# A change to a kernel

A Trainium2 kernel in raw Bass. Each change is traced through the code before it is run; then its result is given, and at the end why.

## The inputs

From the reference program:

~~~python
kernel_name = 'mk_recurrent_d1_jaxref_r8_c84225'
_drawn_inputs = setup_inputs
def setup_inputs(seed: int=0):
    np.random.seed(seed)
    _w = jnp.asarray
    def _L0_attn_setup():
        import jax, jax.numpy as jnp
        import numpy as np
        H = 16
        EPS = 1e-12
        def _l2norm(t):
            n = jnp.sqrt(jnp.sum(t * t, axis=-1, keepdims=True))
            return t / jnp.maximum(n, EPS)
        key = jax.random.key(seed)
        ks = jax.random.split(key, 7)
        B, L, D = (2, 256, 128)
        s = 0.02
        return {'x': jax.random.normal(ks[0], (B, L, D), dtype=jnp.float32), 'Wq': jax.random.normal(ks[1], (D, D), dtype=jnp.float32) * s, 'Wk': jax.random.normal(ks[2], (D, D), dtype=jnp.float32) * s, 'Wv': jax.random.normal(ks[3], (D, D), dtype=jnp.float32) * s, 'Wo': jax.random.normal(ks[4], (D, D), dtype=jnp.float32) * s, 'Wb': jax.random.normal(ks[5], (D, H), dtype=jnp.float32) * s, 'bb': jnp.zeros((H,), dtype=jnp.float32)}
    _L0_attn_in = _L0_attn_setup()
    def _L0_ffn_setup():
        import jax, jax.numpy as jnp
        import numpy as np
        B, S, D, F, E = (8, 128, 128, 512, 8)
        EPS = 1e-05
        key = jax.random.key(seed)
        ks = jax.random.split(key, 4)
        s = 0.02
        return {'input_features': jax.random.normal(ks[0], (B, S, D), jnp.float32), 'centroids': jax.random.normal(ks[1], (E, D), jnp.float32) * 0.1, 'ln_g': jnp.ones((E, D), jnp.float32), 'ln_b': jnp.zeros((E, D), jnp.float32), 'w1': jax.random.normal(ks[2], (E, D, F), jnp.float32) * s, 'b1': jnp.zeros((E, F), jnp.float32), 'w2': jax.random.normal(ks[3], (E, F, D), jnp.float32) * s, 'b2': jnp.zeros((E, D), jnp.float32)}
    _L0_ffn_in = _L0_ffn_setup()
    _d = {'L0_attn_x': _L0_attn_in['x'], 'L0_attn_Wq': _L0_attn_in['Wq'], 'L0_attn_Wk': _L0_attn_in['Wk'], 'L0_attn_Wv': _L0_attn_in['Wv'], 'L0_attn_Wo': _L0_attn_in['Wo'], 'L0_attn_Wb': _L0_attn_in['Wb'], 'L0_attn_bb': _L0_attn_in['bb'], 'L0_ffn_centroids': _L0_ffn_in['centroids'], 'L0_ffn_ln_g': _L0_ffn_in['ln_g'], 'L0_ffn_ln_b': _L0_ffn_in['ln_b'], 'L0_ffn_w1': _L0_ffn_in['w1'], 'L0_ffn_b1': _L0_ffn_in['b1'], 'L0_ffn_w2': _L0_ffn_in['w2'], 'L0_ffn_b2': _L0_ffn_in['b2']}
    _x0 = _d['L0_attn_x']
    _d['L0_attn_x'] = jax.random.normal(jax.random.fold_in(jax.random.key(seed), 1), (8, 512, 128), dtype=_x0.dtype)
    del _x0
    return _d
def setup_inputs(seed=0):
    import zlib
    import numpy as np
    out = dict(_drawn_inputs(seed))
    spreads = {'L0_attn_bb': (0.0, 0.746),
     'L0_ffn_ln_g': (1.0, 0.6),
     'L0_ffn_ln_b': (0.0, 0.8),
     'L0_ffn_b1': (0.0, 0.8),
     'L0_ffn_b2': (0.0, 0.586)}
    factors = {'L0_attn_Wb': 5.661, 'L0_ffn_centroids': 3.4, 'L0_ffn_w1': 6.354, 'L0_ffn_w2': 4.988}
    for name, (base, spread) in spreads.items():
        noise = np.random.default_rng([zlib.crc32(name.encode()), seed]).standard_normal(out[name].shape)
        drawn = base * np.exp(spread * noise) if base else spread * noise
        out[name] = jnp.asarray(drawn.astype(out[name].dtype))
    for name, factor in factors.items():
        out[name] = (out[name] * factor).astype(out[name].dtype)
    return out
~~~

## The kernel

This version passes the check below. Parts that the changes do not touch are left out, as marked.

~~~python
from contextlib import ExitStack
import concourse.bass as bass
from concourse import mybir
F32 = mybir.dt.float32
BF16 = mybir.dt.bfloat16
I32 = mybir.dt.int32
ALU = mybir.AluOpType
ACT = mybir.ActivationFunctionType
AX = mybir.AxisListType
P = 128
D = 128
H, DH = 16, 8
SEQS, SEQ = 8, 512
NT = SEQS * SEQ // P
TPS = SEQ // P
E, F = 8, 512
FC = F // P
TOKENS = NT * P
SLOTS = NT + E - 1
LEAD = 3
ALL = SLOTS + LEAD
KVW = DH * H * DH
BANK = 512
CQ, CK, CV, CB, CA = 0, D, 2 * D, 3 * D, 3 * D + H
PW = CA + E
RX, RALPHA, RSC1, RSH1, RSC2, RSH2, RS = 0, D, D + 1, D + 2, D + 3, D + 4, D + 5
HALF_ROW = RS
RW = 2 * HALF_ROW
LN_EPS = 1e-5
NORM_EPS2 = 1e-24
NOWHERE = 8192.0
RB = 3
RG = 12
EARLY = 6
FIRST = 3
def build(nc, x, wq, wk, wv, wo, wb, bb, cent, ln_g, ln_b, w1, b1, w2, b2, out):
    rows_dram = nc.dram_tensor("token_rows", (TOKENS, RW), F32).ap()
    first_dram = nc.dram_tensor("token_rows_first_units", (TOKENS, HALF_ROW), F32).ap()
# ... lines 39 to 41 left out
    with ctx:
        def sb(name, shape, dt=F32):
            return ctx.enter_context(nc.sbuf_tensor(name, shape, dt))
        def sem(name):
            return ctx.enter_context(nc.semaphore(name))
        row = sb("row", [P, NT, RW])
        proj = sb("proj", [P, NT, PW])
        wcat = sb("wcat", [D, PW])
        wo_sb = sb("wo_sb", [D, D])
        small = sb("small", [3 * E, D])
        gb = sb("gb", [D, 2 * E])
        bb_bc = sb("bb_bc", [P, H])
        w1_sb = sb("w1_sb", [D, E, F])
        w2_sb = sb("w2_sb", [P, E, FC, D])
        b1_bc = sb("b1_bc", [P, E, F])
        b2_bc = sb("b2_bc", [P, E, D])
        col = sb("col", [P, D])
        colhead = sb("colhead", [P, H, DH])
        pidx = sb("pidx", [P, 1])
# ... lines 61 to 68 left out
        ident = sb("ident", [P, P])
        tri = sb("tri", [P, P])
        before = sb("before", [P, P], BF16)
# ... lines 72 to 100 left out
        nothing = sb("nothing", [P, ALL])
# ... lines 102 to 106 left out
        scmp = sb("scmp", [1, ALL, E - 1])
        sexp = sb("sexp", [1, ALL])
        sexp_i = sb("sexp_i", [1, ALL], I32)
        WORK = max(RB * (2 * F + 5 * D), NT * (3 * H + 2 * E + P // 2 + 3 * ALL // 2))
        work = sb("work", [P, WORK])
        used = [0]
        def part(words):
            used[0] += words
            assert used[0] <= WORK
            return work[:, used[0] - words:used[0]]
# ... lines 117 to 127 left out
        rg = proj
        used[0] = 0
        xl, xlT, y, sg, o = (part(RB * D).rearrange("p (r c) -> p r c", r=RB) for _ in range(5))
        h = part(RB * F).rearrange("p (r f) -> p r f", r=RB)
        hT = part(RB * F).rearrange("p (r c t) -> p r c t", r=RB, c=FC)
        xn = proj[:, RG:2 * RG, 0:D]
        u = kv[:, 0, 0:RB * D].rearrange("p (r c) -> p r c", r=RB)
        bank = ctx.enter_context(nc.psum_tensor("bank", [P, 8, BANK], F32))
        prefix = bank[:, 0:4, :].rearrange("p (i a) c -> p i (a c)", i=2)
        small_ps = bank[:, 6, 0:3 * E]
        ranks_ps = bank[:, 6, 0:(NT + 1) * E]
        rank_ps, total_ps = ranks_ps[:, 0:NT * E], ranks_ps[:, NT * E:]
        inv_ps = bank[:, 7, 0:2 * ALL]
        st_ps = bank[:, 4, 0:D]
        qT_ps = bank[:, 5, 0:P]
        aT_ps = bank[:, 6, 0:P]
        s_ps = bank[:, 7, 0:D]
        h_ps = [bank[:, i, :] for i in (0, 1, 2)]
        hT_ps = [bank[:, i, :] for i in (3, 4, 6)]
        xlT_ps = bank[:, 5, 0:P]
        y_ps = bank[:, 7, 0:D]
        names = """w_in small_in bb_in wo_in ffn_in iota_ok const_ok small_T small_ok dv
            st1_ok var1_ok sqrt1_ok scale1_ok xs_ok xs_act_ok st2_ok xT_ps_ok xT_ok pj_ps_ok pj_ok sq_ok
            sum_ok ss_ok ln2_ok logit_ok lnk_ok lnq_ok r2_ok sig_ok mx_ok alpha_ok pl bvs_ok q_scale_ok scalars_ok
            oh_ok rank_ok digits_ok valid_ok oneh_ok apart_ok ohb_ok inv_ok inv_read idx_ok
            bv_ok qn_ok kv_ok pre_ok m_ok red_ok qk_ok qT_ps_ok qT_ok st_ps_ok st_ok aT_ps_ok aT_ok s_ps_ok s_ok rows_x_out rows_out
            xn_ok xl_ok xlT_ps_ok xlT_ok h_ps_ok h_ok hT_ps_ok hT_ok y_ps_ok y1_ok z_ok u_ok sg_ok y2_ok o_ok o_free"""
        S = {n: sem(n) for n in names.split()}
        (w_in, small_in, bb_in, wo_in, ffn_in, iota_ok, const_ok, small_T, small_ok, dv,
         st1_ok, var1_ok, sqrt1_ok, scale1_ok, xs_ok, xs_act_ok, st2_ok, xT_ps_ok, xT_ok, pj_ps_ok, pj_ok, sq_ok,
         sum_ok, ss_ok, ln2_ok, logit_ok, lnk_ok, lnq_ok, r2_ok, sig_ok, mx_ok, alpha_ok, pl, bvs_ok, q_scale_ok, scalars_ok,
         oh_ok, rank_ok, digits_ok, valid_ok, oneh_ok, apart_ok, ohb_ok, inv_ok, inv_read, idx_ok,
         bv_ok, qn_ok, kv_ok, pre_ok, m_ok, red_ok, qk_ok, qT_ps_ok, qT_ok, st_ps_ok, st_ok, aT_ps_ok, aT_ok, s_ps_ok,
         s_ok, rows_x_out, rows_out,
         xn_ok, xl_ok, xlT_ps_ok, xlT_ok, h_ps_ok, h_ok, hT_ps_ok, hT_ok, y_ps_ok, y1_ok, z_ok, u_ok, sg_ok, y2_ok,
         o_ok, o_free) = S.values()
        x_in = [sem(f"x_in{i}") for i in range(SEQS // 2)]
        gath = [sem(f"gath{i}") for i in range(RG)]
        scat = [sem(f"scat{i}") for i in range(RB)]
        def real(s):
            return not isinstance(s, int) or 0 <= s < SLOTS
        def ahead(eng, *values):
            return [v if isinstance(v, int) else eng.snap(v) for v in values]
        def slot_steps(eng, step, keep, ahead_by):
            known = {}
            def expert_of(s, k):
                if k not in known:
                    at = sexp_i[0:1, s:s + 1] if isinstance(s, int) else sexp_i[0:1, bass.ds(s, 1)]
                    known[k] = eng.value_load(at, min_val=0, max_val=E - 1)
                return known[k]
            for s in range(FIRST):
                step(s, s, 0, expert_of)
            carried = {k: eng.alloc_register(f"expert_{k}") for k in range(FIRST - keep, FIRST + ahead_by)}
            for k, reg in carried.items():
                eng.reg_mov(reg, expert_of(k, k))
            with eng.Fori(0, (SLOTS - FIRST) // RG) as it:
                known.clear()
                for k, reg in carried.items():
                    known[k] = eng.snap(reg, min_val=0, max_val=E - 1)
                for k in range(FIRST, FIRST + RG):
                    step(it * RG + k, k, it, expert_of)
                for k, reg in carried.items():
                    eng.reg_mov(reg, expert_of(it * RG + k + RG, k + RG))
            known.clear()
            for k, reg in carried.items():
                known[SLOTS - FIRST + k] = eng.snap(reg, min_val=0, max_val=E - 1)
            for s in range(SLOTS, SLOTS + FIRST):
                step(s, s, 0, expert_of)
# ... lines 196 to 198 left out
        def _(sp):
            for i in range(SEQS // 2):
                two = slice(i * 2 * TPS, (i + 1) * 2 * TPS)
                sp.dma_start(row[:, two, RX:RX + D], xt[:, two, :]).then_inc(x_in[i], 16)
            sp.dma_start(bb_bc[:, :], bb.partition_broadcast(P)).then_inc(bb_in, 16)
            sp.wait_ge(w_in, 64)
            sp.dma_start(wo_sb[:, :], wo).then_inc(wo_in, 16)
            sp.dma_start(w1_sb[:, :, :], w1.rearrange("e d f -> d e f")).then_inc(ffn_in, 16)
            sp.dma_start(w2_sb[:, :, :, :], w2.rearrange("e (c p) d -> p e c d", p=P)).then_inc(ffn_in, 16)
            sp.dma_start(b1_bc[:, :, :], b1.partition_broadcast(P)).then_inc(ffn_in, 16)
            sp.dma_start(b2_bc[:, :, :], b2.partition_broadcast(P)).then_inc(ffn_in, 16)
            sp.wait_ge(alpha_ok, 1)
            sp.wait_ge(scalars_ok, 1)
            sp.dma_start(first_dram.rearrange("(n p) c -> p n c", p=P), row[:, :, 0:RS]).then_inc(rows_x_out, 16)
            with sp.Fori(0, SEQS) as b:
                sp.wait_ge(s_ok, b * TPS + TPS)
                sp.dma_start(rows_dram[bass.ds(b * SEQ, SEQ), :].rearrange("(j p) c -> p j c", p=P),
                             row[:, bass.ds(b * TPS, TPS), :]).then_inc(rows_out, 16)
        @block.gpsimd
        def _(pool):
            g = nc.gpsimd
            def iota(ap, pattern, base=0, per_partition=0):
                return g.iota(ap, pattern, base=base, channel_multiplier=per_partition, allow_small_or_imprecise_dtypes=True)
# ... lines 222 to 228 left out
            iota(tileno[:, :], [[1, NT]])
            iota(slotno[:, :], [[1, ALL]]).then_inc(iota_ok, 1)
            def squares(b, i, width):
                pool.wait_ge(pj_ok, b * TPS + TPS + TPS)
                pool.wait_ge(sum_ok, b + 1)
                p4 = proj[:, bass.ds(b * TPS, TPS), CQ:CQ + width]
                g.tensor_tensor(sq[i][:, :, 0:width], p4, p4, ALU.mult).then_inc(sq_ok, 1)
# ... lines 236 to 250 left out
            def scale_values(b):
                v4 = proj[:, bass.ds(b * TPS, TPS), CV:CV + D].rearrange("p j (h e) -> p j h e", e=DH)
                g.tensor_tensor(v4, v4, rnorm[:, bass.ds(b * TPS, TPS), 1, :].unsqueeze(3).to_broadcast([P, TPS, H, DH]),
                                ALU.mult).then_inc(bv_ok, 1)
            def norm_queries(b):
                q4 = proj[:, bass.ds(b * TPS, TPS), CQ:CQ + D].rearrange("p j (h d) -> p j h d", d=DH)
                g.tensor_tensor(q4, q4, rnorm[:, bass.ds(b * TPS, TPS), 0, :].unsqueeze(3).to_broadcast([P, TPS, H, DH]),
                                ALU.mult).then_inc(qn_ok, 1)
# ... lines 259 to 286 left out
            def gather(s, to, source, index):
                g.indirect_dma_start(rg[:, s % RG, to], None, source[:, :],
                                     bass.IndirectOffsetOnAxis(ap=index[:, s:s + 1], axis=0)).then_inc(gath[s % RG], 16)
            def write(s):
                if s >= 2:
                    pool.wait_ge(scat[(s - 2) % RB], 16 * ((s - 2) // RB) + 16)
                    pool.sem_inc(o_free, 1)
                pool.wait_ge(o_ok, s + 1)
                g.indirect_dma_start(out_rows[:, :], bass.IndirectOffsetOnAxis(ap=sidx[:, s:s + 1], axis=0),
                                     o[:, s % RB, :], None, bounds_check=TOKENS - 1,
                                     oob_is_err=False).then_inc(scat[s % RB], 16)
            for s in range(EARLY):
                gather(s, slice(0, RS), first_dram, gidx)
            pool.wait_ge(rows_out, 16 * SEQS)
            for s in range(EARLY):
                gather(EARLY + s, slice(0, RW), rows_dram, gidx)
                pool.wait_ge(gath[s], 16)
                gather(s, slice(RS, RW), units_dram, uidx)
                if s >= 3:
# ... lines 306 to 313 left out
            for r in range(RB):
                pool.wait_ge(scat[r], 16 * ((SLOTS - r + RB - 1) // RB))
        @block.scalar
        def _(act):
            a = nc.scalar
            act.dma_start(small[0:E, :], cent).then_inc(small_in, 16)
            act.dma_start(small[E:2 * E, :], ln_g).then_inc(small_in, 16)
            act.dma_start(small[2 * E:3 * E, :], ln_b).then_inc(small_in, 16)
            act.dma_start(wcat[:, CQ:CQ + D], wq).then_inc(w_in, 16)
            act.dma_start(wcat[:, CK:CK + D], wk).then_inc(w_in, 16)
            act.dma_start(wcat[:, CV:CV + D], wv).then_inc(w_in, 16)
            act.dma_start(wcat[:, CB:CB + H], wb).then_inc(w_in, 16)
            act.preload_act_table_set("natural_log_exp_and_others")
            act.wait_ge(small_T, 1)
            a.copy(wcat[:, CA:CA + E], small_ps[:, 0:E])
            a.copy(gb[:, :], small_ps[:, E:3 * E]).then_inc(small_ok, 1)
            def rough_scale_1(i):
                n = halves[i]
                act.wait_ge(var1_ok, i + 1)
                a.activation(tmp[:, n], var1[:, n], ACT.Ln).then_inc(sqrt1_ok, 1)
                act.wait_ge(sqrt1_ok, 2 * i + 1)
                a.activation(row[:, n, RSC1], tmp[:, n], ACT.Exp, scale=-0.5).then_inc(sqrt1_ok, 1)
# ... lines 336 to 338 left out
            def xn_of(b, i, j):
                r = row[:, bass.ds(b * TPS + j, 1), :].rearrange("p o c -> p (o c)")
                a.activation(xs[i][:, j, :], r[:, RX:RX + D], ACT.Identity, bias=r[:, RSH1:RSH1 + 1],
                             scale=r[:, RSC1:RSC1 + 1]).then_inc(xs_act_ok, 1)
            def out_xT(c, j):
                act.wait_ge(xT_ps_ok, c)
                a.copy(xT[:, j % 2, :], bank[:, 4 + j % 2, 0:P]).then_inc(xT_ok, 1)
            def sequence(b, i, more_xn, more_xT):
                n = b * TPS
# ... lines 348 to 350 left out
                for j in range(TPS):
# ... lines 352 to 357 left out
                    act.wait_ge(pj_ps_ok, c[j])
                    a.copy(proj[:, bass.ds(n + j, 1), :], bank[:, j:j + 1, 0:PW]).then_inc(pj_ok, 1)
                    if j == 1 and isinstance(b, int) and b == 0:
                        rough_scale_1(1)
# ... lines 362 to 385 left out
            def out_s(n, c, r):
                act.wait_ge(s_ps_ok, c)
                a.copy(row[:, bass.ds(n, 1), RS:RS + D], s_ps.unsqueeze(1)).then_inc(s_ok, 1)
            def out_aT(c, r):
                act.wait_ge(aT_ps_ok, c)
                a.copy(aT[:, r, :], aT_ps).then_inc(aT_ok, 1)
            def stage(n, j):
                a.copy(qk[:, j % 2:j % 2 + 1, :], proj[:, bass.ds(n, 1), CQ:CQ + 2 * D]).then_inc(qk_ok, 1)
            def partition_one_hot(n):
                if not isinstance(n, int) or n:
                    act.wait_ge(ohb_ok, n)
                a.activation(apart, col[:, :], ACT.Square, bias=pb[:, bass.ds(n, 1)], scale=-1.0).then_inc(apart_ok, 1)
                act.wait_ge(apart_ok, n + 1)
                a.activation(ohb[:, bass.ds(n, 1), :].rearrange("p o c -> p (o c)"), apart, ACT.Relu, bias=1.0,
                             scale=-1.0).then_inc(ohb_ok, 1)
            def tiles(b, first, last):
                at = range(0 if first else -1, TPS)
                c = dict(zip(at, ahead(act, *(b * TPS + j for j in at))))
                g = ahead(act, *(b * (TPS - 1) + j for j in range(TPS)))
                for j in range(TPS):
                    n = b * TPS + j
                    if j:
                        act.wait_ge(qT_ps_ok, g[j])
                        a.copy(qT[:, j % 2, :], qT_ps).then_inc(qT_ok, 1)
                    if j >= 2 or not first:
                        out_s(n - 2, c[j - 1], j % 2)
                    if j >= 1 or not first:
                        out_aT(c[j], (j - 1) % 2)
                    if j == 0 and first:
                        act.wait_ge(st_ps_ok, 1)
                    if j < 2 or not last:
                        if j == 2:
                            act.wait_ge(qn_ok, b + 2)
                        stage(n + 2, j)
                    if j == 1 and first:
                        act.wait_ge(valid_ok, 1)
                        a.activation(oha[:, 2, :, :], oha[:, 0, :, :], ACT.Copy, scale=pplus[:, 0:1]).then_inc(oneh_ok, 1)
                    if first and j >= 2:
                        partition_one_hot(j - 2)
                    elif not first and not last:
                        at = 2 + (b - 1) * (TPS + 1) + j + (j > 2)
                        partition_one_hot(at)
                        if j == 2:
                            partition_one_hot(at + 1)
# ... lines 430 to 439 left out
            act.wait_ge(idx_ok, 1)
            def layernorm_1(s, k, rounds):
                r, n = k % RG, rounds + k // RG
                split = r < EARLY and not (isinstance(n, int) and n == 0)
                act.wait_ge(gath[r], n * 16 + 16 + (16 if split else 0))
                rows = rg[:, r, :]
                a.activation(xn[:, r, :], rows[:, RX:RX + D], ACT.Identity, bias=rows[:, RSH1:RSH1 + 1],
                             scale=rows[:, RSC1:RSC1 + 1]).then_inc(xn_ok, 1)
            def layernorm_2(s, k):
                act.wait_ge(xn_ok, s + 1)
                rows = rg[:, k % RG, :]
                a.activation(xl[:, k % RB, :], xn[:, k % RG, :], ACT.Identity, bias=rows[:, RSH2:RSH2 + 1],
                             scale=rows[:, RSC2:RSC2 + 1]).then_inc(xl_ok, 1)
            def gain_and_shift(s, k, e):
                act.wait_ge(xlT_ps_ok, s + 1)
                a.activation(xlT[:, k % RB, :], xlT_ps, ACT.Identity, bias=gb[:, bass.ds(e + E, 1)],
                             scale=gb[:, bass.ds(e, 1)]).then_inc(xlT_ok, 1)
            for s in range(3):
                layernorm_1(s, s, 0)
                if s < 2:
                    layernorm_2(s, s)
            gain_and_shift(0, 0, act.value_load(sexp_i[0:1, 0:1], min_val=0, max_val=E - 1))
            def step(s, k, rounds, expert_of):
                if real(s):
                    layernorm_2(s + 2, k + 2)
                    layernorm_1(s + 3, k + 3, rounds)
                if real(s - 3):
                    act.wait_ge(z_ok, s - 2)
                    a.activation(sg[:, k % RB, :], y[:, k % RB, :], ACT.Sigmoid).then_inc(sg_ok, 1)
                if real(s):
                    gain_and_shift(s + 1, k + 1, expert_of(s + 1, k + 1))
                    expert_of(s + 2, k + 2)
                if real(s - 1):
                    act.wait_ge(hT_ps_ok, s)
                    a.activation(hT[:, (k - 1) % RB, :, :].rearrange("p c t -> p (c t)"), hT_ps[(k - 1) % RB],
                                 ACT.Relu).then_inc(hT_ok, 1)
            slot_steps(act, step, 0, 2)
        @block.tensor
        def _(pe):
            t = nc.tensor
            pe.wait_ge(const_ok, 1)
            pe.wait_ge(small_in, 48)
            t.transpose(small_ps, small[:, :], ident[0:3 * E, 0:3 * E]).then_inc(small_T, 1)
            pe.wait_ge(small_ok, 1)
            pe.wait_ge(w_in, 64)
            def turn_xn(i, j):
                t.transpose(bank[:, 4 + j % 2, 0:P], xs[i][:, j, :], ident[:, :]).then_inc(xT_ps_ok, 1)
            def sequence(b, i, more):
                n = b * TPS
                c = ahead(pe, *(n + j + 1 for j in range(TPS)))
                a2, a3, s2 = ahead(pe, 2 * b + 1, 2 * b + 2, b + 2)
                for j in range(TPS):
# ... lines 492 to 501 left out
                    pe.wait_ge(pj_ok, c[j])
                    t.matmul(bank[:, j, 0:PW], xT[:, j % 2, :], wcat[:, :], start=True, stop=True).then_inc(pj_ps_ok, 1)
            pe.wait_ge(xs_ok, 1)
            turn_xn(0, 0)
# ... lines 506 to 513 left out
            for back in range(1, NT + 1):
                last = t.matmul(ranks_ps[:, back * E:], ones[:, :], oh2[:, 0:(NT + 1 - back) * E], start=False,
                                stop=(back == NT))
            last.then_inc(rank_ok, 1)
            pe.wait_ge(wo_in, 16)
            def turn_output(j, c, g):
                pe.wait_ge(red_ok, c[j + 1])
                if not isinstance(c[j], int) or c[j] > 1:
                    pe.wait_ge(aT_ok, c[j - 1])
                if j % TPS == 0:
                    t.transpose(aT_ps, attn[:, j % 2, :], ident[:, :]).then_inc(aT_ps_ok, 1)
                else:
                    t.matmul(aT_ps, attn[:, j % 2, :], ident[:, :], start=True, stop=False)
                    pe.wait_ge(qT_ok, g[j])
                    pe.wait_ge(st_ok, g[j])
                    t.matmul(aT_ps, state[:, j % TPS - 1, :], qT[:, j % 2, :], start=False, stop=True).then_inc(aT_ps_ok, 1)
            def output_product(j, c):
                pe.wait_ge(aT_ok, c[j])
                if not isinstance(c[j], int) or c[j] > 1:
                    pe.wait_ge(s_ok, c[j - 1])
                t.matmul(s_ps, aT[:, j % 2, :], wo_sb[:, :], start=True, stop=True).then_inc(s_ps_ok, 1)
            def tiles(b, first, last):
                at = range(-2, TPS + 1) if first else range(-3, TPS + 1)
                c = dict(zip(at, ahead(pe, *(b * TPS + j + 1 for j in at))))
                g = {j: s for j, s in zip(range(TPS), ahead(pe, *(b * (TPS - 1) + j for j in range(TPS))))}
                g[-1] = g[0]
                for j in range(TPS):
                    def sums(half):
                        return t.matmul(prefix[:, j % 2, half * BANK:(half + 1) * BANK], tri[:, :],
                                        kv[:, j % 2, half * BANK:(half + 1) * BANK], start=True, stop=True)
                    pe.wait_ge(kv_ok, c[j])
                    if j >= 2 or not first:
                        pe.wait_ge(m_ok, c[j - 2])
                    sums(0)
                    pe.wait_ge(qk_ok, c[j])
                    if j:
                        if j > 1 or not first:
                            pe.wait_ge(qT_ok, g[j - 1])
                        t.transpose(qT_ps, qk[:, j % 2, 0:D], ident[:, :]).then_inc(qT_ps_ok, 1)
                    sums(1).then_inc(pre_ok, 1)
                    if j < TPS - 1:
                        if j or not first:
                            pe.wait_ge(st_ok, g[j])
                        t.matmul(st_ps, qk[:, j % 2, D:2 * D],
                                 proj[:, bass.ds(b * TPS + j, 1), CV:CV + D].rearrange("p o c -> p (o c)"), start=(j == 0),
                                 stop=True, skip_group_check=True).then_inc(st_ps_ok, 1)
                    if j == 0 and last:
                        pe.wait_ge(inv_read, 1)
                    if j >= 2 or not first:
                        output_product(j - 2, c)
                    if j or not first:
                        turn_output(j - 1, c, g)
# ... lines 566 to 571 left out
            for n in range(NT):
                last = t.matmul(inv_ps, ohb[:, n, :], oha[:, 1:3, n, :], start=(n == 0), stop=(n == NT - 1))
            last.then_inc(inv_ok, 1)
            tiles(SEQS - 1, False, True)
            c = {j: (SEQS - 1) * TPS + j + 1 for j in range(TPS + 1)}
            g = {j: (SEQS - 1) * (TPS - 1) + j for j in range(TPS)}
            turn_output(TPS - 1, c, g)
            output_product(TPS - 2, c)
            output_product(TPS - 1, c)
            pe.wait_ge(ffn_in, 64)
            def transpose_x(s, k):
                pe.wait_ge(xl_ok, s + 1)
                t.transpose(xlT_ps, xl[:, k % RB, :], ident[:, :]).then_inc(xlT_ps_ok, 1)
            transpose_x(0, 0)
            def step(s, k, rounds, expert_of):
                if real(s):
                    e = expert_of(s, k)
                    pe.wait_ge(xlT_ok, s + 1)
                    t.matmul(h_ps[k % RB], xlT[:, k % RB, :],
                             w1_sb[:, bass.ds(e, 1), :].rearrange("p o f -> p (o f)"), start=True,
                             stop=True).then_inc(h_ps_ok, 1)
                    if real(s + 1):
                        expert_of(s + 1, k + 1)
                    transpose_x(s + 1, k + 1)
                if real(s - 1):
                    r = (k - 1) % RB
                    pe.wait_ge(h_ok, s)
                    for c in range(FC):
                        last = t.transpose(hT_ps[r][:, c * P:c * P + P], h[:, r, c * P:c * P + P], ident[:, :])
                    last.then_inc(hT_ps_ok, 1)
                if real(s - 2):
                    r = (k - 2) % RB
                    e = expert_of(s - 2, k - 2)
                    pe.wait_ge(hT_ok, s - 1)
                    if real(s - 3):
                        pe.wait_ge(y1_ok, s - 2)
                    for c in range(FC):
                        last = t.matmul(y_ps, hT[:, r, c, :],
                                        w2_sb[:, bass.ds(e, 1), c, :].rearrange("p o d -> p (o d)"),
                                        start=(c == 0), stop=(c == FC - 1))
                    last.then_inc(y_ps_ok, 1)
            slot_steps(pe, step, 2, 1)
        @block.vector
        def _(dve):
            v = nc.vector
            chain = [0]
            def link(ins, meanwhile=None):
                chain[0] += 1
                ins.then_inc(dv, 1)
                if meanwhile:
                    meanwhile()
                dve.wait_ge(dv, chain[0])
            dve.wait_ge(iota_ok, 1)
            v.memset(ones[:, :], 1.0)
            v.memset(row[:, :, RS + D:RW], 0.0)
            v.memset(oh_all[:, NT, :], 0.0)
            for z in pe8:
                v.memset(z[:, :], 0.0)
            link(v.tensor_single_scalar(phead_i[:, :], pidx_i[:, :], 3, ALU.arith_shift_right))
            v.tensor_scalar(tri[:, :], col[:, :], pidx[:, 0:1], None, ALU.is_ge)
            v.tensor_scalar(before[:, :], col[:, :], pidx[:, 0:1], None, ALU.is_gt)
            v.tensor_scalar(ident[:, :], col[:, :], pidx[:, 0:1], None, ALU.is_equal).then_inc(const_ok, 1)
            link(v.tensor_copy(phead[:, :], phead_i[:, :]))
            v.tensor_scalar(same_head[:, :], colhead[:, :, :].rearrange("p h d -> p (h d)"), phead[:, 0:1], None, ALU.is_equal)
            dve.sem_inc(sum_ok, 2)
            def mean_and_variance(st, mean, var, tmp, meanwhile=None):
                v.tensor_tensor(mean, st[:, :, 1], st[:, :, 4], ALU.add)
                v.tensor_tensor(tmp, st[:, :, 1], st[:, :, 4], ALU.subtract)
                link(v.tensor_tensor(var, st[:, :, 2], st[:, :, 5], ALU.add), meanwhile)
                v.tensor_scalar(mean, mean, 0.5, None, ALU.mult)
                v.scalar_tensor_tensor(tmp, tmp, 0.25, tmp, ALU.mult, ALU.mult)
                link(v.tensor_scalar(var, var, 1.0 / D, LN_EPS, ALU.mult, ALU.add), meanwhile)
                return v.tensor_tensor(var, var, tmp, ALU.add)
            def newton(r, a_, t_, meanwhile=None):
                link(v.tensor_tensor(t_, r, r, ALU.mult), meanwhile)
                link(v.scalar_tensor_tensor(t_, t_, -0.5, a_, ALU.mult, ALU.mult), meanwhile)
                return v.scalar_tensor_tensor(r, t_, 1.5, r, ALU.add, ALU.mult)
            taken = [0]
            def statistics_of_x():
                n = taken[0]
                taken[0] += 1
                if n % (2 * TPS) == 0:
                    dve.wait_ge(x_in[n // (2 * TPS)], 16)
                return v.bn_stats(st1[:, n, :], row[:, n, RX:RX + D])
# ... lines 656 to 670 left out
            def xn_of(b, i):
                for j in range(2):
                    r = row[:, bass.ds(b * TPS + j, 1), :].rearrange("p o c -> p (o c)")
                    last = v.tensor_scalar(xs[i][:, j, :], r[:, RX:RX + D], r[:, RSC1:RSC1 + 1], r[:, RSH1:RSH1 + 1],
                                           ALU.mult, ALU.add)
                last.then_inc(xs_ok, 1)
            def statistics(b, i, count, count_act):
                dve.wait_ge(xs_ok, count)
                for j in range(TPS):
                    if j == 2:
                        dve.wait_ge(xs_act_ok, count_act)
                    last = v.bn_stats(st2[:, bass.ds(b * TPS + j, 1), :].rearrange("p o c -> p (o c)"), xs[i][:, j, :])
                last.then_inc(st2_ok, 1)
            def squared_norms(b, i, count):
                dve.wait_ge(sq_ok, count)
                v.tensor_reduce(ss[:, bass.ds(b * TPS, TPS), :, :].rearrange("p j a h -> p j (a h)"),
                                sq[i].rearrange("p j (h d) -> p j h d", d=DH), AX.X, ALU.add).then_inc(sum_ok, 1)
# ... lines 688 to 706 left out
            def clamp(part):
                return v.tensor_scalar(part, part, NORM_EPS2, None, ALU.max)
# ... lines 709 to 715 left out
            def last_sums(half):
                link(v.tensor_reduce(ss[:, NT - TPS:NT, half, :],
                                     sq[1][:, :, half * D:(half + 1) * D].rearrange("p j (h d) -> p j h d", d=DH), AX.X, ALU.add))
                clamp(ss[:, done:NT, half, :]).then_inc(ss_ok, 1)
# ... lines 720 to 727 left out
            def over_tiles(ap):
                return ap.unsqueeze(1).to_broadcast([P, NT, E])
            def over_experts(ap):
                return ap.unsqueeze(2).to_broadcast([P, NT, E])
# ... lines 732 to 767 left out
            def slot_experts():
                link(v.tensor_tensor(scmp[:, :, :], slotno[0:1, :].unsqueeze(2).to_broadcast([1, ALL, E - 1]),
                                     pe8[es][0:1, 4:4 + E - 1].unsqueeze(1).to_broadcast([1, ALL, E - 1]), ALU.is_ge))
                link(v.tensor_reduce(sexp[:, :], scmp[:, :, :], AX.X, ALU.add))
                v.tensor_copy(sexp_i[:, :], sexp[:, :])
            def slot_tokens():
                dve.wait_ge(inv_ok, 1)
                v.tensor_copy(inv[:, :, :].rearrange("p a s -> p (a s)"), inv_ps).then_inc(inv_read, 1)
                dve.wait_ge(inv_read, 1)
                v.scalar_tensor_tensor(tok[:, :], inv[:, 0, :], float(P), inv[:, 1, :], ALU.mult, ALU.add)
                link(v.tensor_scalar(nothing[:, :], inv[:, 1, :], 0.0, None, ALU.is_equal))
                link(v.scalar_tensor_tensor(past[:, :], nothing[:, :], NOWHERE, tok[:, :], ALU.mult, ALU.add))
                v.tensor_scalar(past[:, :], past[:, :], -1.0, None, ALU.add)
                link(v.tensor_tensor(tok[:, :], nothing[:, :], tok[:, :], ALU.add))
                v.tensor_copy(sidx[:, :], past[:, :])
                link(v.tensor_scalar(tok[:, :], tok[:, :], -1.0, None, ALU.add))
                link(v.tensor_copy(gidx[:, :], tok[:, :]))
                link(v.tensor_scalar(tok[:, 0:EARLY], tok[:, 0:EARLY], 2.0, 1.0, ALU.mult, ALU.add))
                v.tensor_copy(uidx[:, :], tok[:, 0:EARLY]).then_inc(idx_ok, 1)
            dve.sem_inc(red_ok, 1)
            dve.wait_ge(qn_ok, 1)
            def tiles(b):
                counts = ahead(dve, *(b * TPS + j + 1 for j in range(TPS)))
                states = ahead(dve, *(b * (TPS - 1) + j + 1 for j in range(TPS - 1)))
                for j in range(TPS):
                    n = b * TPS + j
                    q3 = proj[:, bass.ds(n, 1), CQ:CQ + D].rearrange("p o (h d) -> p (o d) h", d=DH)
                    if j == 0:
                        dve.wait_ge(qn_ok, b + 1)
                    dve.wait_ge(red_ok, counts[j])
                    dve.wait_ge(pre_ok, counts[j])
                    v.tensor_tensor(m[:, :].rearrange("p (d h e) -> p d h e", d=DH, h=H),
                                    prefix[:, j % 2, :].rearrange("p (d h e) -> p d h e", d=DH, h=H),
                                    q3.unsqueeze(3).to_broadcast([P, DH, H, DH]), ALU.mult).then_inc(m_ok, 1)
                    if j < TPS - 1:
                        dve.wait_ge(st_ps_ok, states[j])
                        v.tensor_tensor(state[:, j, :], st_ps, same_head[:, :], ALU.mult).then_inc(st_ok, 1)
                    dve.wait_ge(m_ok, counts[j])
                    v.tensor_reduce(attn[:, j % 2, :], m[:, :].rearrange("p (d c) -> p c d", d=DH), AX.X,
                                    ALU.add).then_inc(red_ok, 1)
            with dve.Fori(0, SEQS - 1) as b:
                tiles(b)
            slot_experts()
            slot_tokens()
            tiles(SEQS - 1)
            dve.wait_ge(ffn_in, 64)
            def step(s, k, rounds, expert_of):
                a, ra, ga = real(s - 3), k % RB, (k - 3) % RG
                if a:
                    e = expert_of(s - 3, k - 3)
                    dve.wait_ge(y_ps_ok, s - 2)
                    v.tensor_tensor(y[:, ra, :], y_ps, b2_bc[:, bass.ds(e, 1), :].rearrange("p o d -> p (o d)"),
                                    ALU.add).then_inc(y1_ok, 1)
                    dve.wait_ge(y1_ok, s - 2)
                    v.scalar_tensor_tensor(y[:, ra, :], y[:, ra, :], rg[:, ga, RALPHA:RALPHA + 1], xn[:, ga, :],
                                           ALU.mult, ALU.add).then_inc(z_ok, 1)
                    dve.wait_ge(z_ok, s - 2)
                    if ga < EARLY:
                        n = rounds if not isinstance(s, int) else (s - 3) // RG
                        dve.wait_ge(gath[ga], n * 16 + 32)
                    v.tensor_tensor(u[:, ra, :], y[:, ra, :], rg[:, ga, RS:RS + D], ALU.mult).then_inc(u_ok, 1)
                if real(s):
                    e = expert_of(s, k)
                    dve.wait_ge(h_ps_ok, s + 1)
                    v.tensor_tensor(h[:, ra, :], h_ps[ra], b1_bc[:, bass.ds(e, 1), :].rearrange("p o f -> p (o f)"),
                                    ALU.add).then_inc(h_ok, 1)
                    if real(s + 1):
                        expert_of(s + 1, k + 1)
                if a:
                    dve.wait_ge(sg_ok, s - 2)
                    dve.wait_ge(u_ok, s - 2)
                    v.tensor_tensor(u[:, ra, :], u[:, ra, :], sg[:, ra, :], ALU.mult).then_inc(y2_ok, 1)
                    dve.wait_ge(y2_ok, s - 2)
                    dve.wait_ge(o_free, s - 2)
                    v.tensor_tensor(o[:, ra, :], u[:, ra, :], rg[:, ga, RX:RX + D], ALU.add).then_inc(o_ok, 1)
            slot_steps(dve, step, 3, 1)
_INS = ["L0_attn_x", "L0_attn_Wq", "L0_attn_Wk", "L0_attn_Wv", "L0_attn_Wo", "L0_attn_Wb", "L0_attn_bb",
        "L0_ffn_centroids", "L0_ffn_ln_g", "L0_ffn_ln_b", "L0_ffn_w1", "L0_ffn_b1", "L0_ffn_w2", "L0_ffn_b2"]
def kernel(**inputs):
    import numpy as _np
    import concourse.bacc as _bacc
    from concourse.bass_utils import run_bass_kernel_spmd as _run
    nc = _bacc.Bacc("TRN2", target_bir_lowering=False, num_devices=1)
    arrays, args = {}, []
    for name in _INS:
        a = _np.ascontiguousarray(inputs[name])
        arrays[f"in_{name}"] = a
        args.append(nc.dram_tensor(f"in_{name}", a.shape, mybir.dt.from_np(a.dtype), kind="ExternalInput").ap())
    args.append(nc.dram_tensor("out_dram", (SEQS, SEQ, D), F32, kind="ExternalOutput").ap())
    build(nc, *args)
    r = _run(nc, [arrays], core_ids=[0])
    return r.results[0]["out_dram"]
~~~

## The check

Each version is built for the chip and then run in the instruction-level simulator with its race detector on. The run must end, and the outputs must be finite and agree with the reference within bounds. A version can fail by a data race, a semaphore race, a deadlock, NaN or inf, wrong values, a read of memory that it has not written, or a refusal by the build. The simulator fills memory that was never written with NaN and refuses most reads of bytes that still belong to an earlier tile.

## Change 1, to the kernel above

~~~diff
--- before.py
+++ after.py
@@ -48,13 +48,15 @@
         proj = sb("proj", [P, NT, PW])
         wcat = sb("wcat", [D, PW])
         wo_sb = sb("wo_sb", [D, D])
-        small = sb("small", [3 * E, D])
+        small = sb("small", [(3 + FC) * E, D])
         gb = sb("gb", [D, 2 * E])
         bb_bc = sb("bb_bc", [P, H])
         w1_sb = sb("w1_sb", [D, E, F])
         w2_sb = sb("w2_sb", [P, E, FC, D])
-        b1_bc = sb("b1_bc", [P, E, F])
-        b2_bc = sb("b2_bc", [P, E, D])
+        b1_sb = sb("b1_sb", [P, E, FC])
+        b2_sb = sb("b2_sb", [1, E, D])
+        w1s = [sb(f"w1s{i}", [D, F]) for i in range(2)]
+        ones_row = sb("ones_row", [1, P])
         col = sb("col", [P, D])
         colhead = sb("colhead", [P, H, DH])
         pidx = sb("pidx", [P, 1])
@@ -107,7 +109,7 @@
         scmp = sb("scmp", [1, ALL, E - 1])
         sexp = sb("sexp", [1, ALL])
         sexp_i = sb("sexp_i", [1, ALL], I32)
-        WORK = max(RB * (2 * F + 5 * D), NT * (3 * H + 2 * E + P // 2 + 3 * ALL // 2))
+        WORK = max(RB * (F + 5 * D), NT * (3 * H + 2 * E + P // 2 + 3 * ALL // 2))
         work = sb("work", [P, WORK])
         used = [0]
         def part(words):
@@ -128,13 +130,12 @@
         rg = proj
         used[0] = 0
         xl, xlT, y, sg, o = (part(RB * D).rearrange("p (r c) -> p r c", r=RB) for _ in range(5))
-        h = part(RB * F).rearrange("p (r f) -> p r f", r=RB)
         hT = part(RB * F).rearrange("p (r c t) -> p r c t", r=RB, c=FC)
         xn = proj[:, RG:2 * RG, 0:D]
         u = kv[:, 0, 0:RB * D].rearrange("p (r c) -> p r c", r=RB)
         bank = ctx.enter_context(nc.psum_tensor("bank", [P, 8, BANK], F32))
         prefix = bank[:, 0:4, :].rearrange("p (i a) c -> p i (a c)", i=2)
-        small_ps = bank[:, 6, 0:3 * E]
+        small_ps = bank[:, 6, 0:(3 + FC) * E]
         ranks_ps = bank[:, 6, 0:(NT + 1) * E]
         rank_ps, total_ps = ranks_ps[:, 0:NT * E], ranks_ps[:, NT * E:]
         inv_ps = bank[:, 7, 0:2 * ALL]
@@ -142,16 +143,15 @@
         qT_ps = bank[:, 5, 0:P]
         aT_ps = bank[:, 6, 0:P]
         s_ps = bank[:, 7, 0:D]
-        h_ps = [bank[:, i, :] for i in (0, 1, 2)]
-        hT_ps = [bank[:, i, :] for i in (3, 4, 6)]
+        hT_ps = [bank[:, i, :] for i in (0, 1)]
         xlT_ps = bank[:, 5, 0:P]
-        y_ps = bank[:, 7, 0:D]
+        y_ps = [bank[:, i, 0:D] for i in (6, 7)]
         names = """w_in small_in bb_in wo_in ffn_in iota_ok const_ok small_T small_ok dv
             st1_ok var1_ok sqrt1_ok scale1_ok xs_ok xs_act_ok st2_ok xT_ps_ok xT_ok pj_ps_ok pj_ok sq_ok
             sum_ok ss_ok ln2_ok logit_ok lnk_ok lnq_ok r2_ok sig_ok mx_ok alpha_ok pl bvs_ok q_scale_ok scalars_ok
             oh_ok rank_ok digits_ok valid_ok oneh_ok apart_ok ohb_ok inv_ok inv_read idx_ok
             bv_ok qn_ok kv_ok pre_ok m_ok red_ok qk_ok qT_ps_ok qT_ok st_ps_ok st_ok aT_ps_ok aT_ok s_ps_ok s_ok rows_x_out rows_out
-            xn_ok xl_ok xlT_ps_ok xlT_ok h_ps_ok h_ok hT_ps_ok hT_ok y_ps_ok y1_ok z_ok u_ok sg_ok y2_ok o_ok o_free"""
+            xn_ok xl_ok xlT_ps_ok xlT_ok w1_ok hT_ps_ok b1_ok hT_ok y_ps_ok z_ok u_ok sg_ok y2_ok o_ok o_free"""
         S = {n: sem(n) for n in names.split()}
         (w_in, small_in, bb_in, wo_in, ffn_in, iota_ok, const_ok, small_T, small_ok, dv,
          st1_ok, var1_ok, sqrt1_ok, scale1_ok, xs_ok, xs_act_ok, st2_ok, xT_ps_ok, xT_ok, pj_ps_ok, pj_ok, sq_ok,
@@ -159,7 +159,7 @@
          oh_ok, rank_ok, digits_ok, valid_ok, oneh_ok, apart_ok, ohb_ok, inv_ok, inv_read, idx_ok,
          bv_ok, qn_ok, kv_ok, pre_ok, m_ok, red_ok, qk_ok, qT_ps_ok, qT_ok, st_ps_ok, st_ok, aT_ps_ok, aT_ok, s_ps_ok,
          s_ok, rows_x_out, rows_out,
-         xn_ok, xl_ok, xlT_ps_ok, xlT_ok, h_ps_ok, h_ok, hT_ps_ok, hT_ok, y_ps_ok, y1_ok, z_ok, u_ok, sg_ok, y2_ok,
+         xn_ok, xl_ok, xlT_ps_ok, xlT_ok, w1_ok, hT_ps_ok, b1_ok, hT_ok, y_ps_ok, z_ok, u_ok, sg_ok, y2_ok,
          o_ok, o_free) = S.values()
         x_in = [sem(f"x_in{i}") for i in range(SEQS // 2)]
         gath = [sem(f"gath{i}") for i in range(RG)]
@@ -205,8 +205,7 @@
             sp.dma_start(wo_sb[:, :], wo).then_inc(wo_in, 16)
             sp.dma_start(w1_sb[:, :, :], w1.rearrange("e d f -> d e f")).then_inc(ffn_in, 16)
             sp.dma_start(w2_sb[:, :, :, :], w2.rearrange("e (c p) d -> p e c d", p=P)).then_inc(ffn_in, 16)
-            sp.dma_start(b1_bc[:, :, :], b1.partition_broadcast(P)).then_inc(ffn_in, 16)
-            sp.dma_start(b2_bc[:, :, :], b2.partition_broadcast(P)).then_inc(ffn_in, 16)
+            sp.dma_start(b2_sb[:, :, :], b2.unsqueeze(0)).then_inc(ffn_in, 16)
             sp.wait_ge(alpha_ok, 1)
             sp.wait_ge(scalars_ok, 1)
             sp.dma_start(first_dram.rearrange("(n p) c -> p n c", p=P), row[:, :, 0:RS]).then_inc(rows_x_out, 16)
@@ -319,6 +318,7 @@
             act.dma_start(small[0:E, :], cent).then_inc(small_in, 16)
             act.dma_start(small[E:2 * E, :], ln_g).then_inc(small_in, 16)
             act.dma_start(small[2 * E:3 * E, :], ln_b).then_inc(small_in, 16)
+            act.dma_start(small[3 * E:, :], b1.rearrange("e (c p) -> (e c) p", p=P)).then_inc(small_in, 16)
             act.dma_start(wcat[:, CQ:CQ + D], wq).then_inc(w_in, 16)
             act.dma_start(wcat[:, CK:CK + D], wk).then_inc(w_in, 16)
             act.dma_start(wcat[:, CV:CV + D], wv).then_inc(w_in, 16)
@@ -326,7 +326,8 @@
             act.preload_act_table_set("natural_log_exp_and_others")
             act.wait_ge(small_T, 1)
             a.copy(wcat[:, CA:CA + E], small_ps[:, 0:E])
-            a.copy(gb[:, :], small_ps[:, E:3 * E]).then_inc(small_ok, 1)
+            a.copy(gb[:, :], small_ps[:, E:3 * E])
+            a.copy(b1_sb[:, :, :].rearrange("p e c -> p (e c)"), small_ps[:, 3 * E:]).then_inc(small_ok, 1)
             def rough_scale_1(i):
                 n = halves[i]
                 act.wait_ge(var1_ok, i + 1)
@@ -460,26 +461,25 @@
                     layernorm_2(s, s)
             gain_and_shift(0, 0, act.value_load(sexp_i[0:1, 0:1], min_val=0, max_val=E - 1))
             def step(s, k, rounds, expert_of):
+                if real(s - 1):
+                    act.wait_ge(b1_ok, s)
+                    a.activation(hT[:, (k - 1) % RB, :, :], hT[:, (k - 1) % RB, :, :], ACT.Relu).then_inc(hT_ok, 1)
                 if real(s):
                     layernorm_2(s + 2, k + 2)
-                    layernorm_1(s + 3, k + 3, rounds)
-                if real(s - 3):
-                    act.wait_ge(z_ok, s - 2)
-                    a.activation(sg[:, k % RB, :], y[:, k % RB, :], ACT.Sigmoid).then_inc(sg_ok, 1)
+                if real(s - 2):
+                    act.wait_ge(z_ok, s - 1)
+                    a.activation(sg[:, (k - 2) % RB, :], y[:, (k - 2) % RB, :], ACT.Sigmoid).then_inc(sg_ok, 1)
                 if real(s):
                     gain_and_shift(s + 1, k + 1, expert_of(s + 1, k + 1))
                     expert_of(s + 2, k + 2)
-                if real(s - 1):
-                    act.wait_ge(hT_ps_ok, s)
-                    a.activation(hT[:, (k - 1) % RB, :, :].rearrange("p c t -> p (c t)"), hT_ps[(k - 1) % RB],
-                                 ACT.Relu).then_inc(hT_ok, 1)
+                    layernorm_1(s + 3, k + 3, rounds)
             slot_steps(act, step, 0, 2)
         @block.tensor
         def _(pe):
             t = nc.tensor
             pe.wait_ge(const_ok, 1)
-            pe.wait_ge(small_in, 48)
-            t.transpose(small_ps, small[:, :], ident[0:3 * E, 0:3 * E]).then_inc(small_T, 1)
+            pe.wait_ge(small_in, 64)
+            t.transpose(small_ps, small[:, :], ident[0:(3 + FC) * E, 0:(3 + FC) * E]).then_inc(small_T, 1)
             pe.wait_ge(small_ok, 1)
             pe.wait_ge(w_in, 64)
             def turn_xn(i, j):
@@ -578,39 +578,35 @@
             turn_output(TPS - 1, c, g)
             output_product(TPS - 2, c)
             output_product(TPS - 1, c)
-            pe.wait_ge(ffn_in, 64)
+            pe.wait_ge(ffn_in, 48)
             def transpose_x(s, k):
                 pe.wait_ge(xl_ok, s + 1)
                 t.transpose(xlT_ps, xl[:, k % RB, :], ident[:, :]).then_inc(xlT_ps_ok, 1)
             transpose_x(0, 0)
             def step(s, k, rounds, expert_of):
                 if real(s):
-                    e = expert_of(s, k)
                     pe.wait_ge(xlT_ok, s + 1)
-                    t.matmul(h_ps[k % RB], xlT[:, k % RB, :],
-                             w1_sb[:, bass.ds(e, 1), :].rearrange("p o f -> p (o f)"), start=True,
-                             stop=True).then_inc(h_ps_ok, 1)
-                    if real(s + 1):
-                        expert_of(s + 1, k + 1)
+                    pe.wait_ge(w1_ok, s + 1)
+                    for c in range(FC):
+                        last = t.matmul(hT_ps[k % 2][:, c * P:(c + 1) * P], w1s[k % 2][:, c * P:(c + 1) * P],
+                                        xlT[:, k % RB, :], start=True, stop=True)
+                    last.then_inc(hT_ps_ok, 1)
                     transpose_x(s + 1, k + 1)
                 if real(s - 1):
-                    r = (k - 1) % RB
-                    pe.wait_ge(h_ok, s)
+                    e = expert_of(s - 1, k - 1)
+                    if real(s - 3):
+                        pe.wait_ge(z_ok, s - 2)
+                    t.matmul(y_ps[(k - 1) % 2], ones_row[:, :], b2_sb[:, bass.ds(e, 1), :].rearrange("p o d -> p (o d)"),
+                             start=True, stop=False)
+                    pe.wait_ge(hT_ok, s)
                     for c in range(FC):
-                        last = t.transpose(hT_ps[r][:, c * P:c * P + P], h[:, r, c * P:c * P + P], ident[:, :])
-                    last.then_inc(hT_ps_ok, 1)
-                if real(s - 2):
-                    r = (k - 2) % RB
-                    e = expert_of(s - 2, k - 2)
-                    pe.wait_ge(hT_ok, s - 1)
-                    if real(s - 3):
-                        pe.wait_ge(y1_ok, s - 2)
-                    for c in range(FC):
-                        last = t.matmul(y_ps, hT[:, r, c, :],
+                        last = t.matmul(y_ps[(k - 1) % 2], hT[:, (k - 1) % RB, c, :],
                                         w2_sb[:, bass.ds(e, 1), c, :].rearrange("p o d -> p (o d)"),
-                                        start=(c == 0), stop=(c == FC - 1))
+                                        start=False, stop=(c == FC - 1))
                     last.then_inc(y_ps_ok, 1)
-            slot_steps(pe, step, 2, 1)
+                if real(s):
+                    expert_of(s, k)
+            slot_steps(pe, step, 1, 0)
         @block.vector
         def _(dve):
             v = nc.vector
@@ -623,6 +619,7 @@
                 dve.wait_ge(dv, chain[0])
             dve.wait_ge(iota_ok, 1)
             v.memset(ones[:, :], 1.0)
+            v.memset(ones_row[:, :], 1.0)
             v.memset(row[:, :, RS + D:RW], 0.0)
             v.memset(oh_all[:, NT, :], 0.0)
             for z in pe8:
@@ -810,37 +807,40 @@
             slot_experts()
             slot_tokens()
             tiles(SEQS - 1)
-            dve.wait_ge(ffn_in, 64)
+            dve.wait_ge(ffn_in, 48)
+            def take_w1(s, k, e):
+                v.tensor_copy(w1s[k % 2][:, :], w1_sb[:, bass.ds(e, 1), :].rearrange("p o f -> p (o f)")).then_inc(w1_ok, 1)
+            take_w1(0, 0, dve.value_load(sexp_i[0:1, 0:1], min_val=0, max_val=E - 1))
             def step(s, k, rounds, expert_of):
-                a, ra, ga = real(s - 3), k % RB, (k - 3) % RG
-                if a:
-                    e = expert_of(s - 3, k - 3)
-                    dve.wait_ge(y_ps_ok, s - 2)
-                    v.tensor_tensor(y[:, ra, :], y_ps, b2_bc[:, bass.ds(e, 1), :].rearrange("p o d -> p (o d)"),
-                                    ALU.add).then_inc(y1_ok, 1)
-                    dve.wait_ge(y1_ok, s - 2)
-                    v.scalar_tensor_tensor(y[:, ra, :], y[:, ra, :], rg[:, ga, RALPHA:RALPHA + 1], xn[:, ga, :],
+                done, r, ga = real(s - 2), (k - 2) % RB, (k - 2) % RG
+                if real(s):
+                    expert_of(s + 1, k + 1)
+                if done:
+                    dve.wait_ge(y_ps_ok, s - 1)
+                    v.scalar_tensor_tensor(y[:, r, :], y_ps[(k - 2) % 2], rg[:, ga, RALPHA:RALPHA + 1], xn[:, ga, :],
                                            ALU.mult, ALU.add).then_inc(z_ok, 1)
-                    dve.wait_ge(z_ok, s - 2)
+                if real(s):
+                    take_w1(s + 1, k + 1, expert_of(s + 1, k + 1))
+                if done:
+                    dve.wait_ge(z_ok, s - 1)
                     if ga < EARLY:
-                        n = rounds if not isinstance(s, int) else (s - 3) // RG
-                        dve.wait_ge(gath[ga], n * 16 + 32)
-                    v.tensor_tensor(u[:, ra, :], y[:, ra, :], rg[:, ga, RS:RS + D], ALU.mult).then_inc(u_ok, 1)
+                        dve.wait_ge(gath[ga], (rounds + (k - 2) // RG) * 16 + 32)
+                    v.tensor_tensor(u[:, r, :], y[:, r, :], rg[:, ga, RS:RS + D], ALU.mult).then_inc(u_ok, 1)
                 if real(s):
                     e = expert_of(s, k)
-                    dve.wait_ge(h_ps_ok, s + 1)
-                    v.tensor_tensor(h[:, ra, :], h_ps[ra], b1_bc[:, bass.ds(e, 1), :].rearrange("p o f -> p (o f)"),
-                                    ALU.add).then_inc(h_ok, 1)
-                    if real(s + 1):
-                        expert_of(s + 1, k + 1)
-                if a:
-                    dve.wait_ge(sg_ok, s - 2)
-                    dve.wait_ge(u_ok, s - 2)
-                    v.tensor_tensor(u[:, ra, :], u[:, ra, :], sg[:, ra, :], ALU.mult).then_inc(y2_ok, 1)
-                    dve.wait_ge(y2_ok, s - 2)
-                    dve.wait_ge(o_free, s - 2)
-                    v.tensor_tensor(o[:, ra, :], u[:, ra, :], rg[:, ga, RX:RX + D], ALU.add).then_inc(o_ok, 1)
-            slot_steps(dve, step, 3, 1)
+                    dve.wait_ge(hT_ps_ok, s + 1)
+                    v.tensor_tensor(hT[:, k % RB, :, :], hT_ps[k % 2].rearrange("p (c t) -> p c t", c=FC),
+                                    b1_sb[:, bass.ds(e, 1), :].rearrange("p o c -> p (o c)").unsqueeze(2).to_broadcast([P, FC, P]),
+                                    ALU.add).then_inc(b1_ok, 1)
+                    expert_of(s + 2, k + 2)
+                if done:
+                    dve.wait_ge(sg_ok, s - 1)
+                    dve.wait_ge(u_ok, s - 1)
+                    v.tensor_tensor(u[:, r, :], u[:, r, :], sg[:, r, :], ALU.mult).then_inc(y2_ok, 1)
+                    dve.wait_ge(y2_ok, s - 1)
+                    dve.wait_ge(o_free, s - 1)
+                    v.tensor_tensor(o[:, r, :], u[:, r, :], rg[:, ga, RX:RX + D], ALU.add).then_inc(o_ok, 1)
+            slot_steps(dve, step, 0, 2)
 _INS = ["L0_attn_x", "L0_attn_Wq", "L0_attn_Wk", "L0_attn_Wv", "L0_attn_Wo", "L0_attn_Wb", "L0_attn_bb",
         "L0_ffn_centroids", "L0_ffn_ln_g", "L0_ffn_ln_b", "L0_ffn_w1", "L0_ffn_b1", "L0_ffn_w2", "L0_ffn_b2"]
 def kernel(**inputs):
~~~

### Trace

1. Hunks in order.
- Tensors: `small` grows to 56 rows; `b1_bc` and `b2_bc` give way to `b1_sb [P,E,FC]`, `b2_sb [1,E,D]`, two `w1s [D,F]` and `ones_row [1,P]`.
- `WORK` loses one F term; `h` goes and `hT` moves to its offset.
- PSUM: `small_ps` has 56 columns; `hT_ps` takes banks 0, 1; `y_ps` takes 6, 7.
- Semaphores: `h_ps_ok`, `h_ok`, `y1_ok` leave; `w1_ok`, `b1_ok` arrive.
- SP: `ffn_in` now gets three DMAs. ACT: a fourth `small_in` DMA, a third copy, a reordered `step`.
- PE: 56-row transpose, `w1s` as stationary operand, bias by a one-row matmul, `slot_steps(pe, step, 1, 0)`.
- DVE: `ones_row` memset, `take_w1`, z straight from PSUM, b1 add into `hT`, `slot_steps(dve, step, 0, 2)`.

2. Space. ALL = 42, so the second `WORK` term is 32·(48+16+64+63) = 6112 and governs before and after. Per partition 20480 bytes leave, and 128 + 4096 + 4096 + 512 arrive. The total falls.

3. Setup. Four DMAs give `small_in` 64, matching the wait. Rows 24..55 hold b1 as (e c), and the copy writes `b1_sb` as "p (e c)": same order. `ident[0:56, 0:56]` fits the 56 input rows, and the output is [128,56] in bank 6. `small_ok` sits on the last of three ACT copies; the Trainium skill's page on PSUM calls the ScalarE queue strict FIFO. Could DVE read `b1_sb` early? It reads after `hT_ps_ok`, raised by PE long after PE's wait on `small_ok`. `ffn_in` is 3·16 = 48, waited in full by PE and DVE. `ones_row` is written before `ident` on DVE, and PE later waits on `w1_ok`, a much later DVE increment.

4. First use of reused PSUM. Bank 0 at slot 0: the old reader is DVE's product with `prefix`. PE waits `w1_ok` 1, which `take_w1(0)` raises after `tiles(SEQS - 1)` and its `m_ok` waits. Bank 6 at slot 0: the old reader is ACT's copy of `aT_ps`; `output_product(TPS - 1, c)` waits `aT_ok` 32. Bank 7 at slot 1 (s=2): the old reader is ACT's `out_s`. Its last call is partly left out, but the attention work precedes `act.wait_ge(idx_ok, 1)`, and PE has waited `xlT_ok` 3, raised after it.

5. `w1s` and `hT_ps`. Does `take_w1(s+1)` overwrite a weight still streaming? It writes `w1s[(s+1)%2]`, last read by slot s-1. DVE waited `hT_ps_ok` s in step s-1's b1 add. Does PE refill bank (s+2)%2 while DVE reads slot s? PE waits `w1_ok` s+3, raised in DVE step s+1 after the b1 add of step s. In numbers, slot 2 reuses bank 0; `w1_ok` 3 comes in step 1, behind step 0's add. In the loop RG = 12 is even and a multiple of 3, so `k % 2` and `k % RB` agree with the slot. The four `start=True` products each finish in one matmul on disjoint columns, so clearing bits loses nothing.

6. `hT`. DVE writes `hT[s%3]`, previously read by the y matmul of slot s-3. In step s DVE has already waited `y_ps_ok` s-1, which covers slot s-2. ACT's in-place Relu waits `b1_ok` s for slot s-1, and PE waits `hT_ok` s. The routing data formerly under those words is overwritten by DVE at the same point as `h` was, though the parts on lines 117-127 are left out.

7. `y_ps`. Slot s-1 writes bank (s-1)%2, last read for slot s-3; `pe.wait_ge(z_ok, s - 2)` covers it under `real(s - 3)`. At s=1 and s=2 both banks are fresh. The bias matmul has K=1, [1,128] by [1,128], with `start=True, stop=False`, then four with `start=False` in the same bank: the flag rules of the skill's PSUM page hold. Its row group overlaps those of the K=128 matmuls, and MATMULs complete in program order by the skill's TensorE page. z has one PSUM tensor input and `xn` in SBUF, within the limit of one.

8. Remaining DVE and ACT buffers. `u` waits `z_ok` s-1 after z. `sg[q%3]` is overwritten after `z_ok` q+1, and z(q) follows the read of `sg` for q-3 on DVE. `y[q%3]` was read by the Sigmoid of q-3, whose `sg_ok` DVE waited, and by DVE's own `u` product of q-3, whose `u_ok` it waited. `layernorm_2(s+2)` needs `xn_ok` s+3, given by `layernorm_1(s+2)` at the end of step s-1; at s=0 the prologue made three. `xl[(s+2)%3]` was read for slot s-1, and `gain_and_shift(s)` had waited its `xlT_ps_ok`.

9. Gather counts. For slot s-2 the wait is `(rounds + (k - 2) // RG) * 16 + 32`. At s=2: 32, both early gathers. At k=14: ga = 0 and round it+1, so 16(it+1)+32. At s=39: slot 37, ga=1, 3·16+32 = 80, with rounds 0. These agree with two increments in round 0 and one per later round. `o_free` asks q+1 for slot q, as before; its initial increment is not printed, and the demand per slot is the same.

10. Registers. PE carries key 2: step 2 loads it, step 3 uses it, step 14 loads 14, and the tail maps 36+2 = 38, which s=39 uses. DVE carries 3 and 4: step 1 loads 3 and step 2 loads 4; the last trip loads 15 and 16. Index 40 at most is read, below 42. PE's first load follows `w1_ok`, which comes after `slot_experts`.

11. Cycle? ACT step s needs b1 of s-1, from DVE step s-1, from PE's first half of step s-1, which needs `xlT_ok` s (ACT step s-2) and `w1_ok` s (DVE step s-2). ACT's `z_ok` s-1 needs the y product of slot s-2, which needs the Relu of ACT step s-1. DVE's end of step s-1 needs `sg_ok` s-2, ACT step s-1, whose z DVE had already issued. `xlT_ps_ok` s+2 needs `xl_ok` s+2 from ACT step s-1. Every edge goes backwards. On the pool side, the gather for slot s+3 reuses row s-9, long finished; its loop on lines 306-313 is left out. In the tail, `real` stops PE, ACT and DVE after slot 38: 39 outputs.

12. Weighing. No fault was found. The riskiest new access is PE's refill of `hT_ps[k % 2]` together with DVE's overwrite of `w1s[k % 2]`; `pe.wait_ge(w1_ok, s + 1)` closes the first and `dve.wait_ge(hT_ps_ok, s + 1)` the second. The remaining risk lies in the unseen pool loop and aliases. The forecast is a pass.

Verdict before the run: it passes the check (chance of passing: 86 in 100).

### Result

The version passed the check.

## Why change 1 passed

A near version failed with a data race:

~~~text
PsumBankConflict: PSUM bank conflict (core 0): PE WRITE(bank) and the earlier DVE READ(bank) both use PSUM bank 6, partitions 0-31, and nothing orders them: the earlier instruction is DVE instruction #488 and engine PE is only synchronized with DVE instructions through #485.
[cut]
~~~

From that version to this one:

~~~diff
--- before.py
+++ after.py
@@ -595,4 +595,6 @@
                 if real(s - 1):
                     e = expert_of(s - 1, k - 1)
+                    if real(s - 3):
+                        pe.wait_ge(z_ok, s - 2)
                     t.matmul(y_ps[(k - 1) % 2], ones_row[:, :], b2_sb[:, bass.ds(e, 1), :].rearrange("p o d -> p (o d)"),
                              start=True, stop=False)
~~~

The weak point is the reuse of `y_ps[(k - 1) % 2]`. Two banks alternate, so the bias matmul of slot s-1 overwrites what DVE's z read for slot s-3. `pe.wait_ge(z_ok, s - 2)` under `real(s - 3)` orders the pair.

Recounting shows where it is needed. In steps with `real(s)`, `pe.wait_ge(w1_ok, s + 1)` already implies that z, because `take_w1(s)` follows z of slot s-3 on DVE. At s = 39 `real(s)` is false while `real(s - 1)` holds, so PE skips that wait. It then writes slot 38 into `y_ps[0]`, bank 6, which z of slot 36 reads in DVE step 38. `pe.wait_ge(hT_ok, s)` comes only after the bias matmul.

The near version lacks the z wait, and its message names this bank. PE's latest knowledge of DVE is then `hT_ok` 38, hence the b1 add of slot 37. The sigmoid product and the `o` add of slot 35 follow, then z of slot 36 as the third compute instruction, which fits #485 and #488. The message does not map the ids to lines, so the slot numbers rest on this recount; bank 6 and the one wait that differs already point to a refill of `y_ps[0]` against a z read.

The deciding rule is the skill's PSUM page: two engines on one bank and quadrant must be ordered. The code supplies the wait.

The trace in hindsight. The forecast was right. Step 7 decided it: it named the reuse of the bank for slot s-3 and quoted the wait that closes it. 

Step 12 ranked `hT_ps` and `w1s` as riskiest, and no step noticed that in the tail, at s = 39, `w1_ok` no longer stands behind the z wait. Step 4 (`out_s`), step 6 (the aliases) and step 11 (the pool loop) leaned on left-out lines; the initial `o_free` increment of step 9 is unprinted too. The pass settles these doubts for the simulator only; a chip run is not run.

To carry over. When a PSUM tile becomes a two-bank ring, check each refill's wait on the old reader in the pipeline's drain steps too, where waits guarded by `real(s)` that ordered it by accident disappear.
